# A change to a kernel

A Trainium2 kernel in raw Bass. Each change is traced through the code before it is run; then its result is given, and at the end why.

## The inputs

The reference program's inputs, by name, type and shape:

~~~text
x: float32 [1, 64, 256, 256]
L0_conv_pair: float32 [1, 256, 256, 128]
L0_conv_Wq: float32 [256, 256]
L0_conv_bq: float32 [256]
L0_conv_Wk: float32 [256, 256]
L0_conv_bk: float32 [256]
L0_conv_Wv: float32 [256, 256]
L0_conv_bv: float32 [256]
L0_conv_Wpb: float32 [128, 8]
L0_conv_bpb: float32 [8]
L0_conv_Wo: float32 [256, 256]
L0_conv_bo: float32 [256]
L0_conv_gamma: float32 [256]
L0_conv_beta: float32 [256]
L1_conv_z: float32 [1, 256, 33]
L1_conv_Xw1: float32 [33, 64]
L1_conv_Xb1: float32 [64]
L1_conv_Xw2: float32 [64, 64]
L1_conv_Xb2: float32 [64]
L1_conv_Xw3: float32 [64, 64]
L1_conv_Xb3: float32 [64]
L1_conv_Xwo: float32 [64, 64]
L1_conv_Xfreq: float32 [1, 64]
L1_conv_Yw1: float32 [33, 64]
L1_conv_Yb1: float32 [64]
L1_conv_Yw2: float32 [64, 64]
L1_conv_Yb2: float32 [64]
L1_conv_Yw3: float32 [64, 64]
L1_conv_Yb3: float32 [64]
L1_conv_Ywo: float32 [64, 64]
L1_conv_Yfreq: float32 [1, 64]
L1_conv_bias: float32 [64]
L2_conv_z: float32 [1, 256, 33]
L2_conv_Xw1: float32 [33, 64]
L2_conv_Xb1: float32 [64]
L2_conv_Xw2: float32 [64, 64]
L2_conv_Xb2: float32 [64]
L2_conv_Xw3: float32 [64, 64]
L2_conv_Xb3: float32 [64]
L2_conv_Xwo: float32 [64, 64]
L2_conv_Xfreq: float32 [1, 64]
L2_conv_Yw1: float32 [33, 64]
L2_conv_Yb1: float32 [64]
L2_conv_Yw2: float32 [64, 64]
L2_conv_Yb2: float32 [64]
L2_conv_Yw3: float32 [64, 64]
L2_conv_Yb3: float32 [64]
L2_conv_Ywo: float32 [64, 64]
L2_conv_Yfreq: float32 [1, 64]
L2_conv_bias: float32 [64]
L3_conv_z: float32 [1, 256, 33]
L3_conv_Xw1: float32 [33, 64]
L3_conv_Xb1: float32 [64]
L3_conv_Xw2: float32 [64, 64]
L3_conv_Xb2: float32 [64]
L3_conv_Xw3: float32 [64, 64]
L3_conv_Xb3: float32 [64]
L3_conv_Xwo: float32 [64, 64]
L3_conv_Xfreq: float32 [1, 64]
L3_conv_Yw1: float32 [33, 64]
L3_conv_Yb1: float32 [64]
L3_conv_Yw2: float32 [64, 64]
L3_conv_Yb2: float32 [64]
L3_conv_Yw3: float32 [64, 64]
L3_conv_Yb3: float32 [64]
L3_conv_Ywo: float32 [64, 64]
L3_conv_Yfreq: float32 [1, 64]
L3_conv_bias: float32 [64]
~~~

## The kernel

This version passes the check below.

~~~python
import math
from contextlib import ExitStack
import concourse.bass as bass
from concourse import mybir
import numpy as np
L = 256
D = 256
P = 128
B = L // P
H = 8
HD = D // H
Q = H // 4
C_PAIR = 128
LAYERS = 3
HALF = 64
PAD = L + P
LN_EPS = 1e-5
ROUND = 1.5 * 2.0 ** 23
TWO_PI = (6.28125, 0.0019350051879882812, 3.019916e-07)
PI_BELOW = 3.1415925
CHUNK = 8 * L
CHUNKS = L * L // CHUNK
CHUNK_J = CHUNK // P
BUFFERS = 4
def build(nc, x, xT, pairT, w, wpb, bpb, bcol, brow, zT, w1, w2, fbias, decay, ident, cbias, out):
    fp32 = mybir.dt.float32
    f32r = mybir.dt.float32r
    ALU = mybir.AluOpType
    ACT = mybir.ActivationFunctionType
    N = x.shape[0]
    SCALE = 1.0 / math.sqrt(HD)
    filters_dram = nc.dram_tensor("filters_dram", (LAYERS, P, PAD), fp32, kind="Internal").ap()
    with ExitStack() as ctx:
        def sb(name, shape, dtype=fp32):
            return ctx.enter_context(nc.sbuf_tensor(name, shape, dtype))
        def bank(name):
            return ctx.enter_context(nc.psum_tensor(name, [P, 512], fp32))
        def sem(name):
            return ctx.enter_context(nc.semaphore(name))
        W = sb("W", [P, 4, B, D])
        WS = sb("WS", [P, 4, 2, B, D], f32r)
        wpb_sb = sb("wpb_sb", [P, 32])
        bpb_sb = sb("bpb_sb", [P, 1])
        bcol_sb = sb("bcol_sb", [P, 3, Q])
        bq_scaled = sb("bq_scaled", [P, Q])
        brow_sb = sb("brow_sb", [P, 3, D])
        ident_sb = sb("ident_sb", [P, P])
        cbias_sb = sb("cbias_sb", [P, LAYERS, N])
        minus_half = sb("minus_half", [P, B])
        zT_sb = sb("zT_sb", [P, LAYERS, L])
        w1_sb = sb("w1_sb", [P, LAYERS, HALF])
        w2_sb = sb("w2_sb", [P, 3, LAYERS, HALF])
        fbias_sb = sb("fbias_sb", [P, LAYERS, 4])
        decay_sb = sb("decay_sb", [P, L])
        arg = sb("arg", [P, LAYERS, L])
        turns = sb("turns", [P, LAYERS, L])
        hid = sb("hid", [P, LAYERS, L])
        taps = sb("taps", [P, LAYERS, PAD])
        pair_sb = [sb(f"pair_sb{u}", [P, CHUNK]) for u in range(BUFFERS)]
        pb_stage = sb("pb_stage", [P, 2, 512])
        PB = sb("PB", [P, H, B, L])
        XT = sb("XT", [P, B, L])
        XR = sb("XR", [P, B, D])
        XTS = sb("XTS", [P, 2, B, L], f32r)
        QKS = sb("QKS", [P, 4, Q, L], f32r)
        STACK = sb("STACK", [P, 4, 2, Q, L], f32r)
        V = sb("V", [P, B, D])
        PR = sb("PR", [P, H, B, L])
        PT = sb("PT", [P, H, B, L])
        exp_first = sb("exp_first", [P, 1])
        neg_max = sb("neg_max", [P, H, B])
        row_sum = sb("row_sum", [P, H, B])
        inv_sum = sb("inv_sum", [P, H, B])
        AO = sb("AO", [P, 2, Q, L], f32r)
        Y = sb("Y", [P, B, D])
        stats = sb("stats", [P, B, 6])
        mean_var = sb("mean_var", [P, B, 2])
        var_eps = sb("var_eps", [P, B])
        rstd = sb("rstd", [P, B])
        X1 = sb("X1", [P, B, D])
        X = sb("X", [P, B, D])
        U = sb("U", [P, L])
        US = sb("US", [P, 2, L], f32r)
        OUT = sb("OUT", [P, B, D])
        TP = sb("TP", [P, LAYERS, 2, L])
        TYS = sb("TYS", [P, LAYERS, 2, L], f32r)
        TXS = sb("TXS", [P, LAYERS, 2, L], f32r)
        XS = sb("XS", [P, 2, D], f32r)
        S_bank = [bank("S_bank0"), bank("S_bank1")]
        T_bank = [bank("T_bank0"), bank("T_bank1")]
        A_bank = [bank("A_bank0"), bank("A_bank1")]
        C_bank = [bank("C_bank0"), bank("C_bank1")]
        TURN_BANKS = (A_bank[1], C_bank[1])
        ident_loaded = sem("ident_loaded")
        const_loaded = sem("const_loaded")
        brow_loaded = sem("brow_loaded")
        filt_loaded = sem("filt_loaded")
        wpb_loaded = sem("wpb_loaded")
        const_made = sem("const_made")
        ws_ready = sem("ws_ready")
        bq_ready = sem("bq_ready")
        wq_scaled = sem("wq_scaled")
        filt_mm = sem("filt_mm")
        filt_step = sem("filt_step")
        filt_sin = sem("filt_sin")
        filt_stored = sem("filt_stored")
        pair_loaded = [sem(f"pair_loaded{u}") for u in range(BUFFERS)]
        pb_mm = sem("pb_mm")
        pb_copied = sem("pb_copied")
        pb_turned = sem("pb_turned")
        pb_ready = sem("pb_ready")
        xt_loaded = sem("xt_loaded")
        xr_loaded = sem("xr_loaded")
        toep_loaded = [sem(f"toep_loaded{l}") for l in range(LAYERS)]
        out_stored = sem("out_stored")
        q_done, q_ready = sem("q_done"), sem("q_ready")
        k_done, k_ready = sem("k_done"), sem("k_ready")
        v_done, v_ready = sem("v_done"), sem("v_ready")
        xts_ready = sem("xts_ready")
        qks_step = sem("qks_step")
        stack_loaded = [sem(f"stack_loaded{c}") for c in range(4)]
        s_done = sem("s_done")
        max_done = sem("max_done")
        exp_done = sem("exp_done")
        inv_done = sem("inv_done")
        norm_done = sem("norm_done")
        t_done = sem("t_done")
        pt_even, pt_odd = sem("pt_even"), sem("pt_odd")
        av_done = sem("av_done")
        ao_high, ao_low = sem("ao_high"), sem("ao_low")
        wo_done = sem("wo_done")
        xr_biased = sem("xr_biased")
        res_done = sem("res_done")
        ln_step = sem("ln_step")
        rstd_ready = sem("rstd_ready")
        x1_ready = sem("x1_ready")
        c_done = sem("c_done")
        u_ready, u_low = sem("u_ready"), sem("u_low")
        tys_step = [sem(f"tys_step{l}") for l in range(LAYERS)]
        txs_step = [sem(f"txs_step{l}") for l in range(LAYERS)]
        x_ready = sem("x_ready")
        xs_high, xs_low = sem("xs_high"), sem("xs_low")
        dve_idle, pool_idle = sem("dve_idle"), sem("pool_idle")
        def exists(channel):
            return not isinstance(channel, int) or 0 <= channel < N
        def begins(channel, first):
            return exists(channel) and not (isinstance(channel, int) and channel < first)
        def begins(channel, first):
            return exists(channel) and not (isinstance(channel, int) and channel < first)
        def over_channels(eng, step, ahead, behind):
            for n in range(-ahead, behind + 1):
                step(n)
            with eng.Fori(behind + 1, N - ahead) as n:
                step(n)
            for n in range(N - ahead, N + behind):
                step(n)
        def wait(eng, s, value):
            if not (isinstance(value, int) and value <= 0):
                eng.wait_ge(s, value)
        def wait_apart(eng, s, value, idle):
            if not (isinstance(value, int) and value <= 0):
                eng.wait_ge(s, value)
                eng.sem_inc(idle, 1)
        def split_product(psum, high, low, block1, tiles, tile1, low_sem, low_value, signal):
            def wide(m, lhs, tp, start=False, stop=False):
                return nc.tensor.matmul(psum[:, m * L:(m + 1) * L], lhs[:, m * P:(m + 1) * P],
                                        tiles[:, tp, ::-1], start=start, stop=stop)
            for m in range(B):
                wide(m, high, 0, start=True)
                wide(m, high, 1)
                nc.tensor.matmul(psum[:, m * L + P:(m + 1) * L], block1[:, m * P:(m + 1) * P],
                                 tile1[:, :P - 1:-1], start=False, stop=False)
                if m == 0:
                    nc.tensor.wait_ge(low_sem, low_value)
                last = wide(m, low, 0, stop=True)
            last.then_inc(signal, 1)
        PARTS = ((1, 0), (0, 1), (0, 0))
        def project_T(psum, which, signal):
            for m in range(Q):
                for i, (wp, xp) in enumerate(PARTS):
                    for k in range(B):
                        last = nc.tensor.matmul(psum[:, m * L:(m + 1) * L], WS[:, which, wp, k, m * P:(m + 1) * P],
                                                XTS[:, xp, k, :], start=(i + k == 0),
                                                stop=(i + k == len(PARTS) + B - 2))
            last.then_inc(signal, 1)
        def stack(eng, k, c):
            wait(eng, s_done, 8 * (k - 1) + (2 * c + 2))
            eng.wait_ge(qks_step, 4 * k + 4)
            for g, parts in enumerate((slice(0, 3, 2), slice(1, 3, 1), slice(0, 4, 3), slice(1, 4, 2))):
                eng.dma_start(STACK[32 * g:32 * g + 32, c, :, :, :].bitcast(fp32),
                              QKS[32 * c:32 * c + 32, parts, :, :].bitcast(fp32)).then_inc(stack_loaded[c], 16)
        def load_toeplitz(eng, n, layer):
            src = bass.AP(tensor=filters_dram.tensor, offset=filters_dram.offset + n * PAD + layer * P * PAD,
                          ap=[[1, P], [HALF * PAD, 2], [1, L]])
            eng.dma_start(TP[:, layer, :, :], src).then_inc(toep_loaded[layer], 16)
        block = ctx.enter_context(nc.Block())
        @block.sync
        def _(sp):
            def load_pair(u, chunk):
                sp.dma_start(pair_sb[u][:, :], pairT[:, chunk * CHUNK:(chunk + 1) * CHUNK])\
                    .then_inc(pair_loaded[u], 16)
            def load_xt(n):
                sp.dma_start(XT[:, :, :], xT[bass.ds(n, 1), :, :].rearrange("a (k p) l -> p (a k) l", p=P))\
                    .then_inc(xt_loaded, 16)
            def load_x(n):
                sp.dma_start(XR[:, :, :], x[bass.ds(n, 1), :, :].rearrange("a (b p) d -> p (a b) d", p=P))\
                    .then_inc(xr_loaded, 16)
            for dst, src in ((zT_sb, zT), (w1_sb, w1), (w2_sb, w2), (fbias_sb, fbias), (decay_sb, decay)):
                sp.dma_start(dst[tuple(slice(None) for _ in src.shape)], src).then_inc(filt_loaded, 16)
            for dst, src in ((wpb_sb, wpb), (bpb_sb, bpb)):
                sp.dma_start(dst[:, :], src).then_inc(wpb_loaded, 16)
            sp.dma_start(ident_sb[:, :], ident).then_inc(ident_loaded, 16)
            def next_pair(chunk):
                wait(sp, pb_mm, chunk - BUFFERS + 1)
                load_pair(chunk % BUFFERS, chunk)
            for chunk in range(0, BUFFERS):
                next_pair(chunk)
            for which in range(4):
                sp.dma_start(W[:, which, :, :], w[which].rearrange("(k p) d -> p k d", p=P)).then_inc(const_loaded, 16)
                next_pair(BUFFERS + which)
            for dst, src in ((bcol_sb, bcol), (cbias_sb, cbias)):
                sp.dma_start(dst[tuple(slice(None) for _ in src.shape)], src).then_inc(const_loaded, 16)
            load_xt(0)
            for chunk in range(BUFFERS + 4, CHUNKS):
                next_pair(chunk)
                if chunk == 12:
                    load_x(0)
                    sp.dma_start(brow_sb[:, :, :], bass.AP(tensor=brow.tensor, offset=brow.offset,
                                                           ap=[[0, P], [D, 3], [1, D]])).then_inc(brow_loaded, 16)
                if chunk == 20:
                    sp.wait_ge(xts_ready, 2)
                    load_xt(1)
                if chunk == CHUNKS - 4:
                    stack(sp, 0, 0)
                if chunk == CHUNKS - 2:
                    stack(sp, 0, 1)
            stack(sp, 0, 2)
            stack(sp, 0, 3)
            sp.wait_ge(filt_stored, 16 * LAYERS)
            for layer in range(LAYERS):
                load_toeplitz(sp, 0, layer)
            def next_xt(n):
                sp.wait_ge(xts_ready, 2 * n)
                load_xt(n)
            def next_toeplitz(m, layer):
                sp.wait_ge(c_done, 6 * (m - 1) + (2 * layer + 2))
                load_toeplitz(sp, m, layer)
            def next_x(n):
                sp.wait_ge(res_done, n)
                load_x(n)
            def next_stack(n, c):
                stack(sp, n, c)
            def store(m):
                if not exists(m):
                    return
                sp.wait_ge(x_ready, 3 * m + 3)
                sp.dma_start(out[bass.ds(m, 1), :, :].rearrange("a (b p) d -> p (a b) d", p=P),
                             OUT[:, :, :]).then_inc(out_stored, 16)
            def step(n):
                if begins(n - 4, 1):
                    next_toeplitz(n - 4, 0)
                if begins(n - 1, 2):
                    next_xt(n - 1)
                if begins(n - 2, 1):
                    next_stack(n - 2, 0)
                if begins(n - 2, 1):
                    next_stack(n - 2, 1)
                if begins(n - 2, 1):
                    next_stack(n - 2, 2)
                if begins(n - 4, 1):
                    next_toeplitz(n - 4, 1)
                if begins(n - 2, 1):
                    next_stack(n - 2, 3)
                if begins(n - 3, 1):
                    next_x(n - 3)
                if begins(n - 4, 1):
                    next_toeplitz(n - 4, 2)
                store(n - 5)
            over_channels(sp, step, -1, 5)
            sp.wait_ge(out_stored, 16 * N)
        @block.tensor
        def _(pe):
            def filter_layer(stage):
                if stage:
                    pe.wait_ge(filt_sin, stage)
                for layer in range(LAYERS):
                    dst = S_bank[layer // 2][:, (layer % 2) * L:(layer % 2 + 1) * L]
                    for s in range(2):
                        rows = slice(HALF * s, HALF * (s + 1))
                        lhs = w1_sb[rows, layer, :] if stage == 0 else w2_sb[rows, stage - 1, layer, :]
                        rhs = zT_sb[rows, layer, :] if stage == 0 else hid[rows, layer, :]
                        last = nc.tensor.matmul(dst[rows, :], lhs, rhs, start=True, stop=True)
                last.then_inc(filt_mm, 1)
            def pair_bias(chunk):
                pe.wait_ge(pair_loaded[chunk % BUFFERS], 16 * (chunk // BUFFERS) + 16)
                wait(pe, pb_copied, chunk - 1)
                for c in range(4):
                    last = nc.tensor.matmul(T_bank[chunk % 2][32 * c:32 * c + 32, :], wpb_sb[:, :],
                                            pair_sb[chunk % BUFFERS][:, 512 * c:512 * (c + 1)], start=True, stop=True)
                last.then_inc(pb_mm, 1)
            def turn_bias(chunk):
                if chunk < 0:
                    return
                pe.wait_ge(pb_copied, chunk + 1)
                wait(pe, pb_ready, chunk - 1)
                for t in range(4):
                    last = nc.tensor.transpose(TURN_BANKS[chunk % 2][:, t * P:(t + 1) * P],
                                               pb_stage[:, chunk % 2, t * P:(t + 1) * P], ident_sb[:, :])
                last.then_inc(pb_turned, 1)
            def pair_chunks(first, last):
                for chunk in range(first, last):
                    pair_bias(chunk)
                    turn_bias(chunk - 1)
            pe.wait_ge(filt_loaded, 16 * 5)
            filter_layer(0)
            pe.wait_ge(wpb_loaded, 32)
            pe.wait_ge(ident_loaded, 16)
            pair_chunks(0, 2)
            filter_layer(1)
            pair_chunks(2, 7)
            filter_layer(2)
            pair_chunks(7, 12)
            filter_layer(3)
            pair_chunks(12, 18)
            pe.wait_ge(xts_ready, 2)
            pe.wait_ge(ws_ready, 2)
            project_T(C_bank[0], 0, q_done)
            project_T(A_bank[0], 1, k_done)
            def scores(n, h):
                if not exists(n):
                    return
                if h % 2 == 0:
                    pe.wait_ge(stack_loaded[h // 2], 64 * n + 64)
                if isinstance(n, int) and n == 0 and h == 0:
                    pe.wait_ge(filt_step, 1 + 3 * 9 + LAYERS)
                wait(pe, max_done, 16 * n + (2 * h - 2))
                for b in range(B):
                    last = nc.tensor.matmul(S_bank[h % 2][:, b * L:(b + 1) * L],
                                            STACK[:, h // 2, 0, h % 2, b * P:(b + 1) * P],
                                            STACK[:, h // 2, 1, h % 2, :], start=True, stop=True)
                last.then_inc(s_done, 1)
            def values(n):
                if not exists(n):
                    return
                pe.wait_ge(qks_step, 4 * n + 4)
                for t in range(B):
                    for i, (wp, xp) in enumerate(PARTS):
                        for k in range(B):
                            last = nc.tensor.matmul(A_bank[0][:, t * D:(t + 1) * D],
                                                    XTS[:, xp, k, t * P:(t + 1) * P], WS[:, 2, wp, k, :],
                                                    start=(i + k == 0), stop=(i + k == len(PARTS) + B - 2))
                last.then_inc(v_done, 1)
            def transposes(n, h):
                if not exists(n):
                    return
                pe.wait_ge(norm_done, 16 * n + (2 * h + 2))
                wait(pe, (pt_even, pt_odd)[h % 2], 4 * n + h // 2)
                for b in range(B):
                    for j in range(B):
                        last = nc.tensor.transpose(T_bank[h % 2][:, j * L + b * P:j * L + (b + 1) * P],
                                                   PR[:, h, b, j * P:(j + 1) * P], ident_sb[:, :])
                last.then_inc(t_done, 1)
            def attend(n):
                if not exists(n):
                    return
                pe.wait_ge(pt_even, 4 * n + 4)
                pe.wait_ge(pt_odd, 4 * n + 4)
                pe.wait_ge(v_ready, n + 1)
                wait(pe, res_done, n)
                for q in range(Q):
                    for j in range(B):
                        for c in range(4):
                            h = 4 * q + c
                            last = nc.tensor.matmul(A_bank[1][32 * c:32 * c + 32, q * L:(q + 1) * L],
                                                    V[:, j, HD * h:HD * (h + 1)], PT[:, h, j, :],
                                                    start=(j == 0), stop=(j == B - 1))
                last.then_inc(av_done, 1)
            def project_out(n):
                if not exists(n):
                    return
                pe.wait_ge(ao_low, 2 * n + 2)
                for b in range(B):
                    for i, (wp, ap) in enumerate(PARTS):
                        for k in range(Q):
                            last = nc.tensor.matmul(A_bank[1][:, b * D:(b + 1) * D],
                                                    AO[:, ap, k, b * P:(b + 1) * P], WS[:, 3, wp, k, :],
                                                    start=(i + k == 0), stop=(i + k == len(PARTS) + Q - 2))
                last.then_inc(wo_done, 1)
            def next_q(k):
                if not exists(k):
                    return
                pe.wait_ge(xts_ready, 2 * k + 2)
                wait(pe, u_low, 3 * (k - 3) + 1)
                project_T(C_bank[0], 0, q_done)
            def next_k(k):
                if not exists(k):
                    return
                pe.wait_ge(v_ready, k)
                project_T(A_bank[0], 1, k_done)
            def conv(m, layer, side):
                if not exists(m):
                    return
                if side == 0:
                    pe.wait_ge(toep_loaded[layer], 16 * m + 16)
                    if layer == 0:
                        pe.wait_ge(x1_ready, 2 * m + 2)
                        wait(pe, u_low, 3 * m)
                    else:
                        pe.wait_ge(x_ready, 3 * m + layer)
                    if layer == 1:
                        last_q = 4 * m + 14
                        pe.wait_ge(qks_step, min(last_q, 4 * N) if isinstance(m, int) else last_q)
                    pe.wait_ge(xs_high, 3 * m + (layer + 1))
                    pe.wait_ge(txs_step[layer], 2 * m + 2)
                    split_product(C_bank[0], XS[:, 0, :], XS[:, 1, :], (X if layer else X1)[:, 1, :],
                                  TXS[:, layer, :, :], TP[:, layer, 0, :], xs_low, 3 * m + (layer + 1), c_done)
                else:
                    pe.wait_ge(u_ready, 3 * m + (layer + 1))
                    if layer == 0:
                        wait(pe, x_ready, 3 * m)
                    pe.wait_ge(tys_step[layer], 2 * m + 2)
                    split_product(C_bank[1], US[:, 0, :], US[:, 1, :], U,
                                  TYS[:, layer, :, :], TP[:, layer, 1, :], u_low, 3 * m + (layer + 1), c_done)
            pair_chunks(18, 19)
            values(0)
            pair_chunks(19, 21)
            next_q(1)
            pair_chunks(21, CHUNKS)
            turn_bias(CHUNKS - 1)
            def step(n):
                conv(n - 3, 0, 0)
                scores(n - 1, 2)
                scores(n - 1, 3)
                attend(n - 2)
                scores(n - 1, 4)
                scores(n - 1, 5)
                conv(n - 3, 0, 1)
                if begins(n, 2):
                    next_q(n)
                if begins(n, 1):
                    next_k(n)
                scores(n - 1, 6)
                transposes(n - 1, 0)
                transposes(n - 1, 1)
                scores(n - 1, 7)
                conv(n - 3, 1, 0)
                project_out(n - 2)
                conv(n - 3, 1, 1)
                transposes(n - 1, 2)
                transposes(n - 1, 3)
                if begins(n, 1):
                    values(n)
                transposes(n - 1, 4)
                transposes(n - 1, 5)
                conv(n - 3, 2, 0)
                transposes(n - 1, 6)
                transposes(n - 1, 7)
                scores(n, 0)
                scores(n, 1)
                conv(n - 3, 2, 1)
            over_channels(pe, step, 0, 3)
        @block.scalar
        def _(act):
            def sine(stage):
                act.wait_ge(filt_step, 1 + 9 * (stage + 1))
                nc.scalar.activation(hid[:, :, :], arg[:, :, :], ACT.Sin).then_inc(filt_sin, 1)
            def pair_bias(chunk):
                act.wait_ge(pb_mm, chunk + 1)
                nc.scalar.activation(pb_stage[:, chunk % 2, :], T_bank[chunk % 2][:, :], ACT.Identity,
                                     bias=bpb_sb[:, 0:1]).then_inc(pb_copied, 1)
            def turned(chunk):
                if chunk < 0:
                    return
                act.wait_ge(pb_turned, chunk + 1)
                b, j = divmod(chunk * CHUNK_J, L)
                nc.scalar.copy(PB[:, :, b, j:j + CHUNK_J].rearrange("p h (c t) -> p t c h", c=4),
                               TURN_BANKS[chunk % 2][:, :].rearrange("p (t c e) -> p t c e", t=4, c=4)[:, :, :, 0:H])\
                    .then_inc(pb_ready, 1)
            def pair_chunks(first, last):
                for chunk in range(first, last):
                    pair_bias(chunk)
                    turned(chunk - 1)
            act.wait_ge(wpb_loaded, 32)
            sine(0)
            pair_chunks(0, 5)
            sine(1)
            pair_chunks(5, 10)
            sine(2)
            pair_chunks(10, 14)
            act.wait_ge(filt_step, 1 + 3 * 9 + LAYERS)
            for layer in range(LAYERS):
                act.dma_start(filters_dram[layer], taps[:, layer, :]).then_inc(filt_stored, 16)
            act.wait_ge(const_loaded, 16 * 6)
            nc.scalar.mul(bq_scaled[:, :], bcol_sb[:, 0, :], SCALE).then_inc(bq_ready, 1)
            pair_chunks(14, 18)
            def copy_q(n):
                act.wait_ge(q_done, n + 1)
                for c in range(4):
                    wait(act, stack_loaded[c], 64 * n)
                for q in range(Q):
                    nc.scalar.activation(QKS[:, 0, q, :], C_bank[0][:, q * L:(q + 1) * L], ACT.Identity,
                                         bias=bq_scaled[:, q:q + 1]).then_inc(q_ready, 1)
            def copy_k(n):
                act.wait_ge(k_done, n + 1)
                for q in range(Q):
                    nc.scalar.activation(QKS[:, 2, q, :], A_bank[0][:, q * L:(q + 1) * L], ACT.Identity,
                                         bias=bcol_sb[:, 1, q:q + 1]).then_inc(k_ready, 1)
            act.wait_ge(bq_ready, 1)
            copy_q(0)
            copy_k(0)
            pair_chunks(18, CHUNKS - 4)
            nc.scalar.activation(exp_first[:, :], bpb_sb[:, :], ACT.Exp)
            pair_chunks(CHUNKS - 4, CHUNKS)
            turned(CHUNKS - 1)
            def exps(n, h):
                if not exists(n):
                    return
                for b in range(B):
                    act.wait_ge(max_done, 16 * n + (2 * h + b + 1))
                    nc.scalar.activation(PR[:, h, b, :], PR[:, h, b, :], ACT.Exp, bias=neg_max[:, h, b:b + 1],
                                         scale=-1.0, accum_out=row_sum[:, h, b:b + 1]).then_inc(exp_done, 1)
            def copy_v(n):
                if not exists(n):
                    return
                act.wait_ge(v_done, n + 1)
                wait(act, av_done, n)
                nc.scalar.copy(V[:, :, :], A_bank[0][:, :]).then_inc(v_ready, 1)
            def copy_pt(n, h):
                if not exists(n):
                    return
                act.wait_ge(t_done, 8 * n + (h + 1))
                nc.scalar.copy(PT[:, h, :, :], T_bank[h % 2][:, :]).then_inc((pt_even, pt_odd)[h % 2], 1)
            def copy_ao(n, q):
                if not exists(n):
                    return
                act.wait_ge(av_done, n + 1)
                nc.scalar.activation(AO[:, 0, q, :], A_bank[1][:, q * L:(q + 1) * L], ACT.Identity,
                                     bias=bcol_sb[:, 2, q:q + 1]).then_inc(ao_high, 1)
            def toeplitz_x_high(m, layer):
                if not exists(m):
                    return
                act.wait_ge(toep_loaded[layer], 16 * m + 16)
                nc.scalar.copy(TXS[:, layer, 0, :], TP[:, layer, 0, :]).then_inc(txs_step[layer], 1)
            def x_high(m, layer):
                if not exists(m):
                    return
                if layer == 0:
                    act.wait_ge(x1_ready, 2 * m + 2)
                else:
                    act.wait_ge(x_ready, 3 * m + layer)
                nc.scalar.copy(XS[:, 0, :], (X if layer else X1)[:, 0, :]).then_inc(xs_high, 1)
            def copy_u(m, layer):
                if not exists(m):
                    return
                act.wait_ge(c_done, 6 * m + (2 * layer + 1))
                nc.scalar.copy(US[:, 0, :], C_bank[0][:, 0:L])
                nc.scalar.copy(U[:, :], C_bank[0][:, L:2 * L]).then_inc(u_ready, 1)
            def step(n):
                x_high(n - 3, 0)
                toeplitz_x_high(n - 3, 0)
                copy_pt(n - 2, 6)
                exps(n - 1, 0)
                exps(n - 1, 1)
                copy_u(n - 3, 0)
                exps(n - 1, 2)
                exps(n - 1, 3)
                copy_v(n - 1)
                copy_ao(n - 2, 0)
                copy_ao(n - 2, 1)
                toeplitz_x_high(n - 3, 1)
                x_high(n - 3, 1)
                if begins(n, 1):
                    copy_q(n)
                toeplitz_x_high(n - 3, 2)
                if begins(n, 1):
                    copy_k(n)
                copy_pt(n - 1, 0)
                exps(n - 1, 4)
                copy_u(n - 3, 1)
                exps(n - 1, 5)
                exps(n - 1, 6)
                copy_pt(n - 1, 2)
                copy_pt(n - 1, 3)
                x_high(n - 3, 2)
                exps(n - 1, 7)
                copy_pt(n - 1, 4)
                copy_pt(n - 1, 5)
                copy_u(n - 3, 2)
            over_channels(act, step, 0, 3)
        @block.vector
        def _(dve):
            steps = [0]
            def chained(ins):
                steps[0] += 1
                ins.then_inc(filt_step, 1)
                dve.wait_ge(filt_step, steps[0])
            chained(nc.vector.memset(taps[:, :, :], 0.0))
            dve.wait_ge(filt_loaded, 16 * 5)
            for stage in range(3):
                dve.wait_ge(filt_mm, stage + 1)
                for layer in range(LAYERS):
                    chained(nc.vector.tensor_scalar(arg[:, layer, :],
                                                    S_bank[layer // 2][:, (layer % 2) * L:(layer % 2 + 1) * L],
                                                    fbias_sb[:, layer, stage:stage + 1], fbias_sb[:, layer, 3:4],
                                                    ALU.add, ALU.mult))
                chained(nc.vector.tensor_scalar(turns[:, :, :], arg[:, :, :], 1.0 / (2.0 * math.pi), ROUND,
                                                ALU.mult, ALU.add))
                chained(nc.vector.tensor_scalar_sub(turns[:, :, :], turns[:, :, :], ROUND))
                for part in TWO_PI:
                    chained(nc.vector.scalar_tensor_tensor(arg[:, :, :], turns[:, :, :], -part, arg[:, :, :],
                                                           ALU.mult, ALU.add))
                chained(nc.vector.tensor_scalar(arg[:, :, :], arg[:, :, :], PI_BELOW, -PI_BELOW, ALU.min, ALU.max))
            dve.wait_ge(filt_mm, 4)
            for layer in range(LAYERS):
                chained(nc.vector.tensor_tensor(taps[:, layer, 0:L],
                                                S_bank[layer // 2][:, (layer % 2) * L:(layer % 2 + 1) * L],
                                                decay_sb[:, :], ALU.mult))
            dve.wait_ge(const_loaded, 16 * 6)
            nc.vector.tensor_scalar_mul(W[:, 0, :, :].rearrange("p k d -> p (k d)"),
                                        W[:, 0, :, :].rearrange("p k d -> p (k d)"), SCALE).then_inc(wq_scaled, 1)
            dve.wait_ge(wq_scaled, 1)
            flat = "p w k d -> p w (k d)"
            nc.vector.tensor_copy(WS[:, :, 0, :, :].rearrange(flat), W[:, :, :, :].rearrange(flat)).then_inc(ws_ready, 1)
            dve.wait_ge(ws_ready, 1)
            nc.vector.tensor_tensor(WS[:, :, 1, :, :].rearrange(flat), W[:, :, :, :].rearrange(flat),
                                    WS[:, :, 0, :, :].bitcast(fp32).rearrange(flat), ALU.subtract).then_inc(ws_ready, 1)
            def split_low(n, which):
                if not exists(n):
                    return
                ready, psum = ((q_ready, C_bank[0]), (k_ready, A_bank[0]))[which]
                dve.wait_ge(ready, 2 * n + 2)
                for q in range(Q):
                    bias = bcol_sb[:, 1, q:q + 1] if which else bq_scaled[:, q:q + 1]
                    nc.vector.scalar_tensor_tensor(QKS[:, 2 * which + 1, q, :], psum[:, q * L:(q + 1) * L], bias,
                                                   QKS[:, 2 * which, q, :].bitcast(fp32), ALU.add, ALU.subtract)\
                        .then_inc(qks_step, 1)
            dve.wait_ge(bq_ready, 1)
            split_low(0, 0)
            split_low(0, 1)
            def next_image(m, layer):
                dve.wait_ge(c_done, 6 * m + (2 * layer + 2))
                if layer == LAYERS - 1:
                    wait(dve, out_stored, 16 * m)
                dst = OUT if layer == LAYERS - 1 else X
                nc.vector.scalar_tensor_tensor(dst[:, :, :].rearrange("p b d -> p (b d)"),
                                               (X if layer else X1)[:, :, :].rearrange("p b d -> p (b d)"),
                                               cbias_sb[:, layer, bass.ds(m, 1)], C_bank[1][:, :],
                                               ALU.mult, ALU.add).then_inc(x_ready, 1)
            def image(m, layer):
                if exists(m):
                    next_image(m, layer)
            def x_low(m, layer):
                if not exists(m):
                    return
                dve.wait_ge(xs_high, 3 * m + (layer + 1))
                nc.vector.tensor_tensor(XS[:, 1, :], (X if layer else X1)[:, 0, :], XS[:, 0, :].bitcast(fp32),
                                        ALU.subtract).then_inc(xs_low, 1)
            def image_low(m, layer):
                if not exists(m):
                    return
                dve.wait_ge(u_ready, 3 * m + (layer + 1))
                nc.vector.tensor_tensor(US[:, 1, :], C_bank[0][:, 0:L], US[:, 0, :].bitcast(fp32), ALU.subtract)\
                    .then_inc(u_low, 1)
            def maxima(n, h):
                if not exists(n):
                    return
                wait_apart(dve, s_done, 8 * n + (h + 1), dve_idle)
                for b in range(B):
                    if isinstance(n, int) and n == 0 and h == 0:
                        dve.wait_ge(pb_ready, (b + 1) * (CHUNKS // B))
                    nc.vector.tensor_tensor_reduce(out=PR[:, h, b, :], in0=S_bank[h % 2][:, b * L:(b + 1) * L],
                                                   in1=PB[:, h, b, :], scale=-1.0, scalar=3.0e38, op0=ALU.add,
                                                   op1=ALU.min, accum_out=neg_max[:, h, b:b + 1])\
                        .then_inc(max_done, 1)
            def inverse(n, h):
                if not exists(n):
                    return
                dve.wait_ge(exp_done, 16 * n + (2 * h + 2))
                nc.vector.reciprocal(inv_sum[:, h, :], row_sum[:, h, :]).then_inc(inv_done, 1)
            def copy_pt(n, h):
                if not exists(n):
                    return
                dve.wait_ge(t_done, 8 * n + (h + 1))
                nc.vector.tensor_copy(PT[:, h, :, :].rearrange("p j i -> p (j i)"), T_bank[1][:, :])\
                    .then_inc(pt_odd, 1)
            def attention_low(n, q):
                if not exists(n):
                    return
                dve.wait_ge(ao_high, 2 * n + 2)
                nc.vector.scalar_tensor_tensor(AO[:, 1, q, :], A_bank[1][:, q * L:(q + 1) * L],
                                               bcol_sb[:, 2, q:q + 1], AO[:, 0, q, :].bitcast(fp32),
                                               ALU.add, ALU.subtract).then_inc(ao_low, 1)
            def residual(n):
                if not exists(n):
                    return
                dve.wait_ge(wo_done, n + 1)
                dve.wait_ge(xr_biased, n + 1)
                wait(dve, x1_ready, 2 * n)
                nc.vector.tensor_tensor(Y[:, :, :].rearrange("p b d -> p (b d)"), A_bank[1][:, :],
                                        XR[:, :, :].rearrange("p b d -> p (b d)"), ALU.add).then_inc(res_done, 1)
            def statistics(n):
                if not exists(n):
                    return
                dve.wait_ge(res_done, n + 1)
                for b in range(B):
                    nc.vector.bn_stats(stats[:, b, :], Y[:, b, :]).then_inc(ln_step, 1)
            def centre(n):
                if not exists(n):
                    return
                wait_apart(dve, ln_step, 7 * n + 2, dve_idle)
                for b in range(B):
                    nc.vector.bn_aggr(mean_var[:, b, :], stats[:, b, :]).then_inc(ln_step, 1)
                dve.wait_ge(ln_step, 7 * n + 4)
                nc.vector.tensor_scalar_add(var_eps[:, :], mean_var[:, :, 1], LN_EPS).then_inc(ln_step, 1)
                for b in range(B):
                    nc.vector.scalar_tensor_tensor(Y[:, b, :], Y[:, b, :], mean_var[:, b, 0:1], brow_sb[:, 1, :],
                                                   ALU.subtract, ALU.mult).then_inc(ln_step, 1)
            def normalised(n):
                if not exists(n):
                    return
                dve.wait_ge(ln_step, 7 * n + 7)
                dve.wait_ge(rstd_ready, n + 1)
                wait(dve, x_ready, 3 * n - 2)
                for b in range(B):
                    nc.vector.scalar_tensor_tensor(X1[:, b, :], Y[:, b, :], rstd[:, b:b + 1], brow_sb[:, 2, :],
                                                   ALU.mult, ALU.add).then_inc(x1_ready, 1)
            def step(n):
                maxima(n - 1, 5)
                image(n - 3, 0)
                attention_low(n - 2, 0)
                inverse(n - 1, 3)
                x_low(n - 3, 1)
                attention_low(n - 2, 1)
                if begins(n, 1):
                    split_low(n, 0)
                maxima(n - 1, 6)
                if begins(n, 1):
                    split_low(n, 1)
                copy_pt(n - 1, 1)
                maxima(n - 1, 7)
                image_low(n - 3, 1)
                inverse(n - 1, 4)
                residual(n - 2)
                inverse(n - 1, 5)
                statistics(n - 2)
                inverse(n - 1, 6)
                image(n - 3, 1)
                centre(n - 2)
                x_low(n - 3, 2)
                inverse(n - 1, 7)
                normalised(n - 2)
                image_low(n - 3, 2)
                x_low(n - 2, 0)
                maxima(n, 0)
                maxima(n, 1)
                copy_pt(n - 1, 7)
                image(n - 3, 2)
                maxima(n, 2)
                maxima(n, 3)
                image_low(n - 2, 0)
                inverse(n, 0)
                inverse(n, 1)
                inverse(n, 2)
                maxima(n, 4)
            over_channels(dve, step, 0, 3)
        @block.gpsimd
        def _(pool):
            nc.gpsimd.memset(minus_half[:, :], -0.5).then_inc(const_made, 1)
            pool.wait_ge(const_made, 1)
            pool.wait_ge(const_loaded, 16 * 6)
            def split_xt_high(n):
                wait_apart(pool, xt_loaded, 16 * n + 16, pool_idle)
                wait_apart(pool, v_done, n, pool_idle)
                nc.gpsimd.tensor_scalar(XTS[:, 0, :, :], XT[:, :, :], 1.0, 1.0, ALU.mult, ALU.mult)\
                    .then_inc(xts_ready, 1)
            def split_xt_low(n):
                pool.wait_ge(xts_ready, 2 * n + 1)
                nc.gpsimd.tensor_tensor(XTS[:, 1, :, :], XT[:, :, :], XTS[:, 0, :, :].bitcast(fp32), ALU.subtract)\
                    .then_inc(xts_ready, 1)
            def toeplitz_high(m, layer):
                if not exists(m):
                    return
                wait_apart(pool, toep_loaded[layer], 16 * m + 16, pool_idle)
                wait_apart(pool, c_done, 6 * (m - 1) + (2 * layer + 2), pool_idle)
                nc.gpsimd.tensor_scalar(TYS[:, layer, 0, :], TP[:, layer, 1, :], 1.0, 1.0, ALU.mult, ALU.mult)\
                    .then_inc(tys_step[layer], 1)
            def toeplitz_x_low(m, layer):
                if not exists(m):
                    return
                pool.wait_ge(txs_step[layer], 2 * m + 1)
                nc.gpsimd.tensor_tensor(TXS[:, layer, 1, :], TP[:, layer, 0, :],
                                        TXS[:, layer, 0, :].bitcast(fp32), ALU.subtract).then_inc(txs_step[layer], 1)
            def toeplitz_low(m, layer):
                if not exists(m):
                    return
                pool.wait_ge(tys_step[layer], 2 * m + 1)
                nc.gpsimd.tensor_tensor(TYS[:, layer, 1, :], TP[:, layer, 1, :],
                                        TYS[:, layer, 0, :].bitcast(fp32), ALU.subtract).then_inc(tys_step[layer], 1)
            split_xt_high(0)
            split_xt_low(0)
            pool.wait_ge(brow_loaded, 16)
            def normalise(n, h):
                if not exists(n):
                    return
                wait_apart(pool, inv_done, 8 * n + (h + 1), pool_idle)
                for b in range(B):
                    nc.gpsimd.tensor_scalar(PR[:, h, b, :], PR[:, h, b, :], inv_sum[:, h, b:b + 1], 1.0,
                                            ALU.mult, ALU.mult).then_inc(norm_done, 1)
            def bias_x(n):
                if not exists(n):
                    return
                pool.wait_ge(xr_loaded, 16 * n + 16)
                for b in range(B):
                    last = nc.gpsimd.tensor_tensor(XR[:, b, :], XR[:, b, :], brow_sb[:, 0, :], ALU.add)
                last.then_inc(xr_biased, 1)
            def deviation(n):
                if not exists(n):
                    return
                pool.wait_ge(ln_step, 7 * n + 5)
                nc.gpsimd.tensor_tensor(rstd[:, :], var_eps[:, :], minus_half[:, :], ALU.pow).then_inc(rstd_ready, 1)
            def step(n):
                if begins(n - 3, 1):
                    split_xt_high(n - 3)
                if begins(n - 3, 1):
                    split_xt_low(n - 3)
                toeplitz_low(n - 6, 0)
                toeplitz_high(n - 6, 1)
                toeplitz_low(n - 6, 1)
                normalise(n - 4, 0)
                normalise(n - 4, 1)
                normalise(n - 4, 2)
                toeplitz_x_low(n - 6, 1)
                bias_x(n - 5)
                toeplitz_x_low(n - 6, 2)
                normalise(n - 4, 3)
                normalise(n - 4, 4)
                normalise(n - 4, 5)
                toeplitz_high(n - 6, 2)
                normalise(n - 4, 6)
                deviation(n - 5)
                normalise(n - 4, 7)
                toeplitz_low(n - 6, 2)
                toeplitz_high(n - 5, 0)
                toeplitz_x_low(n - 5, 0)
            over_channels(pool, step, -3, 6)
def kernel(**inputs):
    import concourse.bacc as bacc
    from concourse.bass_utils import run_bass_kernel_spmd as run
    a = {k: np.asarray(v) for k, v in inputs.items()}
    f32 = np.float32
    x = a["x"][0]
    n = x.shape[0]
    def on_partitions(blocks, width):
        t = np.zeros((P,) + width, f32)
        for s, per_layer in enumerate(blocks):
            for layer, arr in enumerate(per_layer):
                t[HALF * s:HALF * s + arr.shape[0], layer, :arr.shape[1]] = arr
        return t
    def filt(name):
        return [[a[f"L{layer}_conv_{s}{name}"] for layer in range(1, 4)] for s in "XY"]
    zT = on_partitions([[a[f"L{layer}_conv_z"][0, ::-1].T for layer in range(1, 4)]] * 2, (LAYERS, L))
    w1 = on_partitions(filt("w1"), (LAYERS, HALF))
    w2 = np.stack([on_partitions(filt(k), (LAYERS, HALF)) for k in ("w2", "w3", "wo")], 1)
    fbias = np.zeros((P, LAYERS, 4), f32)
    for k, name in enumerate(("b1", "b2", "b3", "freq")):
        for s, arrs in enumerate(filt(name)):
            for layer, arr in enumerate(arrs):
                fbias[HALF * s:HALF * (s + 1), layer, k] = arr.reshape(-1)
    t = np.linspace(0.0, 1.0, L).astype(f32)
    deltas = np.linspace(math.log(0.01) / 1.5, math.log(0.01) / 0.3, n).astype(f32)
    window = np.exp(-np.abs(deltas)[:, None].astype(np.float64) * t[None, ::-1]).astype(f32)
    decay = np.zeros((P, L), f32)
    decay[0:n] = window / (2 * L)
    decay[HALF:HALF + n] = window
    by_pair = np.arange(D).reshape(4, 2, HD).transpose(1, 0, 2).reshape(D)
    wpb = np.zeros((C_PAIR, 32), f32)
    wpb[:, :H] = a["L0_conv_Wpb"]
    bpb = np.zeros((4, 32), f32)
    bpb[:, :H] = a["L0_conv_bpb"]
    arrays = {
        "x": x,
        "xT": x.transpose(0, 2, 1),
        "pairT": a["L0_conv_pair"][0].reshape(B, P, L, C_PAIR).transpose(3, 0, 2, 1).reshape(C_PAIR, L * L),
        "w": np.stack([a["L0_conv_Wq"][:, by_pair], a["L0_conv_Wk"][:, by_pair], a["L0_conv_Wv"], a["L0_conv_Wo"]]),
        "wpb": wpb,
        "bpb": bpb.reshape(P, 1),
        "bcol": np.stack([b.reshape(Q, P).T for b in
                          (a["L0_conv_bq"][by_pair], a["L0_conv_bk"][by_pair], a["L0_conv_bv"])], 1),
        "brow": np.stack([a[f"L0_conv_{k}"] for k in ("bo", "gamma", "beta")]),
        "zT": zT, "w1": w1, "w2": w2, "fbias": fbias, "decay": decay,
        "ident": np.eye(P, dtype=f32),
        "cbias": np.broadcast_to(np.stack([a[f"L{layer}_conv_bias"] for layer in range(1, 4)]), (P, LAYERS, n)),
    }
    arrays = {f"in_{k}": np.ascontiguousarray(v) for k, v in arrays.items()}
    nc = bacc.Bacc("TRN2", target_bir_lowering=False, num_devices=1)
    args = [nc.dram_tensor(k, v.shape, mybir.dt.from_np(v.dtype), kind="ExternalInput").ap() for k, v in arrays.items()]
    args.append(nc.dram_tensor("out", (n, L, D), mybir.dt.float32, kind="ExternalOutput").ap())
    build(nc, *args)
    got = run(nc, [arrays], core_ids=[0])
    return got.results[0]["out"].reshape(1, n, L, D)
~~~

## The check

Each version is built for the chip and then run in the instruction-level simulator with its race detector on. The run must end, and the outputs must be finite and agree with the reference within bounds. A version can fail by a data race, a semaphore race, a deadlock, NaN or inf, wrong values, a read of memory that it has not written, or a refusal by the build. The simulator fills memory that was never written with NaN and refuses most reads of bytes that still belong to an earlier tile.

## Change 1, to the kernel above

~~~diff
--- before.py
+++ after.py
@@ -80,6 +80,7 @@
         X1 = sb("X1", [P, B, D])
         X = sb("X", [P, B, D])
         U = sb("U", [P, L])
+        U0 = sb("U0", [P, L])
         US = sb("US", [P, 2, L], f32r)
         OUT = sb("OUT", [P, B, D])
         TP = sb("TP", [P, LAYERS, 2, L])
@@ -143,8 +144,8 @@
         dve_idle, pool_idle = sem("dve_idle"), sem("pool_idle")
         def exists(channel):
             return not isinstance(channel, int) or 0 <= channel < N
-        def begins(channel, first):
-            return exists(channel) and not (isinstance(channel, int) and channel < first)
+        def is_last(channel):
+            return isinstance(channel, int) and channel == N - 1
         def begins(channel, first):
             return exists(channel) and not (isinstance(channel, int) and channel < first)
         def over_channels(eng, step, ahead, behind):
@@ -161,6 +162,13 @@
             if not (isinstance(value, int) and value <= 0):
                 eng.wait_ge(s, value)
                 eng.sem_inc(idle, 1)
+        def plain_product(psum, block0, block1, tile, signal):
+            for m in range(B):
+                nc.tensor.matmul(psum[:, m * L:(m + 1) * L], block0[:, m * P:(m + 1) * P], tile[:, ::-1],
+                                 start=True, stop=False)
+                last = nc.tensor.matmul(psum[:, m * L + P:(m + 1) * L], block1[:, m * P:(m + 1) * P],
+                                        tile[:, :P - 1:-1], start=False, stop=True)
+            last.then_inc(signal, 1)
         def split_product(psum, high, low, block1, tiles, tile1, low_sem, low_value, signal):
             def wide(m, lhs, tp, start=False, stop=False):
                 return nc.tensor.matmul(psum[:, m * L:(m + 1) * L], lhs[:, m * P:(m + 1) * P],
@@ -410,6 +418,10 @@
                     if layer == 1:
                         last_q = 4 * m + 14
                         pe.wait_ge(qks_step, min(last_q, 4 * N) if isinstance(m, int) else last_q)
+                    if is_last(m):
+                        src = X if layer else X1
+                        plain_product(C_bank[0], src[:, 0, :], src[:, 1, :], TP[:, layer, 0, :], c_done)
+                        return
                     pe.wait_ge(xs_high, 3 * m + (layer + 1))
                     pe.wait_ge(txs_step[layer], 2 * m + 2)
                     split_product(C_bank[0], XS[:, 0, :], XS[:, 1, :], (X if layer else X1)[:, 1, :],
@@ -418,6 +430,10 @@
                     pe.wait_ge(u_ready, 3 * m + (layer + 1))
                     if layer == 0:
                         wait(pe, x_ready, 3 * m)
+                    if is_last(m):
+                        pe.wait_ge(u_low, 3 * m + (layer + 1))
+                        plain_product(C_bank[1], U0[:, :], U, TP[:, layer, 1, :], c_done)
+                        return
                     pe.wait_ge(tys_step[layer], 2 * m + 2)
                     split_product(C_bank[1], US[:, 0, :], US[:, 1, :], U,
                                   TYS[:, layer, :, :], TP[:, layer, 1, :], u_low, 3 * m + (layer + 1), c_done)
@@ -537,12 +553,12 @@
                 nc.scalar.activation(AO[:, 0, q, :], A_bank[1][:, q * L:(q + 1) * L], ACT.Identity,
                                      bias=bcol_sb[:, 2, q:q + 1]).then_inc(ao_high, 1)
             def toeplitz_x_high(m, layer):
-                if not exists(m):
+                if not exists(m) or is_last(m):
                     return
                 act.wait_ge(toep_loaded[layer], 16 * m + 16)
                 nc.scalar.copy(TXS[:, layer, 0, :], TP[:, layer, 0, :]).then_inc(txs_step[layer], 1)
             def x_high(m, layer):
-                if not exists(m):
+                if not exists(m) or is_last(m):
                     return
                 if layer == 0:
                     act.wait_ge(x1_ready, 2 * m + 2)
@@ -553,6 +569,9 @@
                 if not exists(m):
                     return
                 act.wait_ge(c_done, 6 * m + (2 * layer + 1))
+                if is_last(m):
+                    nc.scalar.copy(U0[:, :], C_bank[0][:, 0:L]).then_inc(u_ready, 1)
+                    return
                 nc.scalar.copy(US[:, 0, :], C_bank[0][:, 0:L])
                 nc.scalar.copy(U[:, :], C_bank[0][:, L:2 * L]).then_inc(u_ready, 1)
             def step(n):
@@ -650,13 +669,17 @@
                 if exists(m):
                     next_image(m, layer)
             def x_low(m, layer):
-                if not exists(m):
+                if not exists(m) or is_last(m):
                     return
                 dve.wait_ge(xs_high, 3 * m + (layer + 1))
                 nc.vector.tensor_tensor(XS[:, 1, :], (X if layer else X1)[:, 0, :], XS[:, 0, :].bitcast(fp32),
                                         ALU.subtract).then_inc(xs_low, 1)
             def image_low(m, layer):
                 if not exists(m):
+                    return
+                if is_last(m):
+                    dve.wait_ge(c_done, 6 * m + (2 * layer + 1))
+                    nc.vector.tensor_copy(U[:, :], C_bank[0][:, L:2 * L]).then_inc(u_low, 1)
                     return
                 dve.wait_ge(u_ready, 3 * m + (layer + 1))
                 nc.vector.tensor_tensor(US[:, 1, :], C_bank[0][:, 0:L], US[:, 0, :].bitcast(fp32), ALU.subtract)\
@@ -778,20 +801,20 @@
                 nc.gpsimd.tensor_tensor(XTS[:, 1, :, :], XT[:, :, :], XTS[:, 0, :, :].bitcast(fp32), ALU.subtract)\
                     .then_inc(xts_ready, 1)
             def toeplitz_high(m, layer):
-                if not exists(m):
+                if not exists(m) or is_last(m):
                     return
                 wait_apart(pool, toep_loaded[layer], 16 * m + 16, pool_idle)
                 wait_apart(pool, c_done, 6 * (m - 1) + (2 * layer + 2), pool_idle)
                 nc.gpsimd.tensor_scalar(TYS[:, layer, 0, :], TP[:, layer, 1, :], 1.0, 1.0, ALU.mult, ALU.mult)\
                     .then_inc(tys_step[layer], 1)
             def toeplitz_x_low(m, layer):
-                if not exists(m):
+                if not exists(m) or is_last(m):
                     return
                 pool.wait_ge(txs_step[layer], 2 * m + 1)
                 nc.gpsimd.tensor_tensor(TXS[:, layer, 1, :], TP[:, layer, 0, :],
                                         TXS[:, layer, 0, :].bitcast(fp32), ALU.subtract).then_inc(txs_step[layer], 1)
             def toeplitz_low(m, layer):
-                if not exists(m):
+                if not exists(m) or is_last(m):
                     return
                 pool.wait_ge(tys_step[layer], 2 * m + 1)
                 nc.gpsimd.tensor_tensor(TYS[:, layer, 1, :], TP[:, layer, 1, :],
~~~

### Trace

1. The hunks in order.
- `U0` adds a [P, L] fp32 SBUF tensor, 1 KiB per partition.
- A duplicate `begins` is replaced by `is_last`; the second `begins` stays.
- `plain_product` adds two fp32 matmuls per output half.
- PE `conv` takes the plain path for channel N-1: side 0 into `C_bank[0]`, side 1 into `C_bank[1]`. Side 1 waits on `u_ready` and `u_low`.
- ACT drops `TXS` high and `XS` high for that channel. `copy_u` writes only `U0`, then increments `u_ready`.
- DVE drops `x_low`. `image_low` waits on `c_done` and copies `C_bank[0][:, L:2 * L]` to `U`, incrementing `u_low`.
- Pool drops `toeplitz_high`, `toeplitz_x_low` and `toeplitz_low` for that channel.

2. Is `is_last` seen alike on every engine, or is N-1 sometimes symbolic?
- PE, ACT and DVE use `over_channels(..., 0, 3)`. The loop body ends at n = N-1 and the unrolled tail is n = N, N+1, N+2.
- There m = n-3 is N-3, N-2, N-1, all ints. DVE's `image_low(n - 2, 0)` and `x_low(n - 2, 0)` meet N-1 at n = N+1, also in the tail; within the loop n-2 is at most N-3.
- Pool uses (-3, 6). Its loop ends at n = N+2 and its tail is N+3 to N+5. `toeplitz_high(n - 5, 0)` and `toeplitz_x_low(n - 5, 0)` meet N-1 at n = N+4, and the n-6 calls meet it at n = N+5.
- All engines take the special branch exactly for N-1.

3. Does any wait still need an increment that was dropped? The dropped increments are the last ones of `xs_high`, `xs_low`, `txs_step`, `tys_step`. Their waits for m = N-1 sit in `split_product`, in `conv` after the early `return`, in `x_low`, and in Pool's two low functions; all are skipped. Counts for earlier channels are unchanged, and no channel N follows. `u_ready`, `u_low` and `c_done` still grow by 3, 3 and 6. Closed.

4. Does the DVE order deadlock? Let m = N-1.
- `image_low(m, 0)` runs at DVE step N+1 and waits for `c_done` 6m+1. PE produces it at the start of step N+2, needing `x1_ready` 2m+2 and `u_low` 3m.
- `normalised(m)` and `image_low(m-1, 2)` both come earlier in DVE step N+1, so both are supplied.
- PE then waits for `u_ready` 3m+1 from ACT and `u_low` 3m+1 from DVE; each needs only `c_done` 6m+1.
- `image(m, 0)` follows at DVE step N+2 on `c_done` 6m+2 and gives `x_ready` 3m+1, which releases layer 1.
- Layer 1: `image_low(m, 1)` on 6m+3, `image(m, 1)` on 6m+4. Layer 2: 6m+5 and 6m+6. Every request precedes its dependants in program order. No cycle.

5. Is the data for side 0 ready without the split waits? Layer 0 keeps `toep_loaded` 16m+16 and `x1_ready` 2m+2, covering `TP[:, 0, 0, :]` and both blocks of `X1`. Layers 1 and 2 keep `toep_loaded` and `x_ready` 3m+layer. Side 1 reads `TP[:, layer, 1, :]`, which arrived in the same DMA side 0 waited for. No reload of `TP` follows channel N-1.

6. Who writes `U0` and `U` before they are read, and can an old reader be overtaken?
- `U0` is written by ACT and signalled by `u_ready` 3m+layer+1; `U` by DVE and signalled by `u_low` 3m+layer+1. PE waits on both.
- Overwriting `U` at layer 0 needs `conv(m-1, 2, 1)` to be finished. `c_done` 6m+1 is incremented by a later matmul, and the Trainium skill (TensorE) states that matmuls complete in program order.
- The previous ACT write of `U` is ordered through `u_ready`, PE and `c_done`. At layer 1, the 6m+3 increment follows the layer 0 side 1 product likewise. Closed for SBUF bytes.

7. Does PE overwrite `C_bank[0]` before both readers are done? Layer 1 side 0 waits for `x_ready` 3m+1, which follows `c_done` 6m+2, which followed both waits in side 1. Both reads are finished. `C_bank[1]` is guarded by `x_ready` 3m at layer 0 and by the side 0 wait later. Closed.

8. Are the matmuls legal and right?
- `block0[:, m * P:(m + 1) * P]` is [128, 128] fp32; `tile[:, ::-1]` is [128, 256]. The output is columns 0:256 or 256:512 of one bank.
- The second matmul takes tile elements 255 down to 128 into columns +128 to +255, as `block1`/`tile1` did before, also in fp32.
- The start for m = 1 clears the bank's bits after m = 0 is complete; data stays, and m = 1's second matmul finds its own bits set.
- The split sum was high and low parts of block 0 by the tile's parts; the direct fp32 product replaces it. For side 1, `U0` holds columns 0:L and `U` holds L:2L, matching the old roles. Values hold.

9. Do ACT and DVE touch `C_bank[0]` at the same time?
- ACT: `act.wait_ge(c_done, 6 * m + (2 * layer + 1))`, then `nc.scalar.copy(U0[:, :], C_bank[0][:, 0:L])`.
- DVE: `dve.wait_ge(c_done, 6 * m + (2 * layer + 1))`, then `nc.vector.tensor_copy(U[:, :], C_bank[0][:, L:2 * L])`.
- With m = N-1 and layer 0, both are released by the same increment to 6m+1. Neither waits on the other: ACT's `u_ready` is no longer awaited by DVE, and `u_low` is not awaited by ACT.
- Both read all 128 partitions of one 2 KiB bank, bytes 0 to 1023 and 1024 to 2047. The bytes differ, but the bank and all four quadrants are the same.
- The Trainium skill (PSUM) says two engines on one bank and quadrant raise `PSUM_COLLISION`, a ScalarE read against a VectorE read included, also at disjoint columns.

10. Could other work keep the two apart in time? At layer 0 the last real DVE call before `image_low(N-1, 0)` is `image(N-2, 2)`, released by `c_done` 6m, one product before 6m+1, so DVE likely sits at the wait. ACT reaches `copy_u(N-1, 0)` at step N+2 after `copy_pt(N, 6)` and `exps(N+1, ...)`, all absent, so it waits too. Both start together. Layers 1 and 2 repeat the pairing.

11. Was this bank pairing ordered before? Old `image_low` waited for `u_ready`, attached to ACT's second copy of the bank. `split_low` waits for both `q_ready` or `k_ready` increments, and `attention_low(n, 0)` waits for `ao_high` 2n+2, one more than its own operand needs. These orderings put ACT's reads of a bank before DVE's; the new branch has none.

12. Counts, deadlock, SBUF hazards and values all close. The one open fault is the unordered ACT and DVE read of `C_bank[0]` for channel N-1, met three times and first at layer 0. It is a read against a read of disjoint columns, so a detector that looks only at overlapping bytes would let the version through with right values. If bank conflicts between readers are counted, it stops as a race. The forecast is a PSUM bank conflict, with real doubt.

Verdict before the run: it fails with a data race (chance of passing: 36 in 100).

### Result

The version failed with a data race.

~~~text
PsumBankConflict: PSUM bank conflict (core 0): Activation READ(C_bank0) and the earlier DVE READ(C_bank0) both use PSUM bank 6, partitions 0-31, and nothing orders them: the earlier instruction is DVE instruction #4314 and engine Activation is only synchronized with DVE instructions through #4312.
Prior Instruction I-3274 : DVE TensorCopy wait:S[c_done]>=379 out=[dt.float32@U_set:[[256, 128], [1, 256]]] in=[dt.float32@C_bank0_set+256:[[512, 128], [1, 256]]]  update:S[u_low]++1
Current Instruction I-2598 : ACT TensorCopy wait:S[c_done]>=379 out=[dt.float32@U0_set:[[256, 128], [1, 256]]] in=[dt.float32@C_bank0_set:[[512, 128], [1, 256]]]  update:S[u_ready]++1
~~~

## Trying a fix

Step 9 found this: both instructions wait for `c_done` 379 = 6 * 63 + 1, channel N-1 at layer 0. Activation knows DVE only through #4312, not #4314. A repair can order the two `C_bank0` reads; `u_ready` already marks ACT's read complete.

~~~diff
--- before.py
+++ after.py
@@ -679,5 +679,5 @@
                     return
                 if is_last(m):
-                    dve.wait_ge(c_done, 6 * m + (2 * layer + 1))
+                    dve.wait_ge(u_ready, 3 * m + (layer + 1))
                     nc.vector.tensor_copy(U[:, :], C_bank[0][:, L:2 * L]).then_inc(u_low, 1)
                     return
~~~

DVE now reads `C_bank[0]` only after the `U0` copy has completed, in all three layers, and the matmuls stay covered because ACT waited for `c_done` first. ACT waits for nothing from DVE at that layer, so no cycle arises, and no count changes. The next ACT read follows `u_low` through PE. The remaining risk is a fault hidden behind this first report, such as the accuracy or ordering of the plain product; it looks small. Chance of passing: 91 in 100.

The patched version passed the check.

The run confirms that the check accepts the patched version; it was not run on a chip. The new wait cures the fault and gives up only the overlap of the two half-bank reads for the last channel. "ACT waits for nothing from DVE at that layer" holds for direct waits only: the `c_done` count needs, through PE, DVE's `x1_ready` at layer 0 and its `x_ready` at layers 1 and 2. DVE signals each of these earlier in its program than the `image_low` of that layer, so no cycle follows.

## Why change 1 failed

The deciding rule is that two engines may not use one PSUM bank and quadrant unordered, two reads of disjoint columns included; the Trainium skill's PSUM page states it. Before the change, `dve.wait_ge(u_ready, 3 * m + (layer + 1))` put DVE's read after ACT's copies.

A chip would likely be harmed (not run): that page measured such read pairs raising `PSUM_COLLISION`, status 1004, with mostly wrong data.

The trace in hindsight. The forecast of the trace was right, and step 9 decided it. Recounted, these hold: Pool's tail N+3 to N+5 in step 2, DVE's layer 0 `image_low` for the last channel at step N+1 and PE's first plain product at N+2 in step 4. The failing run settles step 12's doubt: the checker does count two reads of disjoint columns in one bank. Step 10's "Both start together" is shown by no run; missing order suffices. That run did not reach the repeats at layers 1 and 2. The patched version ran through all three layers with DVE's wait changed, and no second fault showed.

To carry over. When a change lets two engines use the same PSUM bank and quadrant after the same producer count, check that the completion of one access is ordered before the other, by a direct wait or through another engine; disjoint columns and read-only access do not make the pair safe.
